# A change to a kernel

A Trainium2 kernel in Tile. Each change is traced through the code before it is run; then its result is given, and at the end why.

## The inputs

From the reference program:

~~~python
kernel_name = 'mk_conv_attn_hybrid_d2_conv_nchw128_669fd6'
~~~

The reference program's inputs, by name, type and shape:

~~~text
x: float32 [8, 128, 64, 64]
L0_conv_w_off: float32 [27, 128, 3, 3]
L0_conv_b_off: float32 [27]
L0_conv_weight: float32 [128, 128, 3, 3]
L0_conv_bias: float32 [128]
L1_attn_W_in: float32 [128, 512]
L1_attn_W_delta: float32 [256, 256]
L1_attn_W_B: float32 [256, 256]
L1_attn_W_C: float32 [256, 256]
L1_attn_W_out: float32 [256, 128]
L1_attn_A: float32 [256, 256]
L1_attn_D: float32 [256]
L1_ffn_router_w: float32 [128, 8]
L1_ffn_router_b: float32 [8]
L1_ffn_expert_w: float32 [8, 128, 128]
L1_ffn_expert_b: float32 [8, 128]
~~~

## The kernel

This version passes the check below.

~~~python
from contextlib import ExitStack
import concourse.bass as bass
import concourse.tile as tile
from concourse import mybir
from concourse._compat import with_exitstack
from concourse.masks import make_identity
FP = mybir.dt.float32
BF = mybir.dt.bfloat16
I32 = mybir.dt.int32
AF = mybir.ActivationFunctionType
ALU = mybir.AluOpType
AX = mybir.AxisListType
P = 128
IMG = 64
NPIX = IMG * IMG
NT = NPIX // P
TAPS = 9
PADW = IMG + 2
CELLS = IMG + 1
NCELL = CELLS * CELLS
DIN = 256
NH = 2
NEXP = 8
QI = 8
BL = 16
CH = 2
NCH = BL // CH
CT = CH * QI
GD = 14
NG = 19
GCOL = 20 * CT
RROW = GD * GCOL
KR = 9 * GD
PAIRS = ((0, 2), (1, 3), (5, 7), (4, 6))
QP = 3
REC = 5 * TAPS
BODY = 32
NBLOCK = NPIX // BL
NSLOT = 12
LAG = 3
CONV_AT = 76
LOADS = 52
@with_exitstack
def kernel_body(
    ctx: ExitStack,
    tc: tile.TileContext,
    x: bass.AP,
    w_off: bass.AP,
    b_off: bass.AP,
    w_conv: bass.AP,
    b_conv: bass.AP,
    w_in: bass.AP,
    w_delta: bass.AP,
    w_b: bass.AP,
    w_c: bass.AP,
    w_out: bass.AP,
    a_t: bass.AP,
    router_w: bass.AP,
    router_b: bass.AP,
    expert_w: bass.AP,
    expert_b: bass.AP,
    out: bass.AP,
):
    nc = tc.nc
    NB = x.shape[0]
    const = ctx.enter_context(tc.tile_pool(name="const", bufs=1))
    dram = ctx.enter_context(
        tc.tile_pool(name="dram", bufs=1, space=bass.MemoryType.DRAM)
    )
    ident = const.tile([P, P], FP, name="ident")
    make_identity(nc, ident)
    ones1 = const.tile([1, P], FP, name="ones1")
    nc.gpsimd.memset(ones1, 1.0)
    rank = const.tile([P, NEXP], FP, name="rank")
    nc.gpsimd.iota(
        rank, pattern=[[-1, NEXP]], base=NEXP,
        channel_multiplier=0, allow_small_or_imprecise_dtypes=True,
    )
    wconv_sb = const.tile([P, TAPS, P], FP, name="wconv_sb")
    nc.scalar.dma_start(out=wconv_sb, in_=w_conv)
    win_sb = const.tile([P, 2 * DIN], FP, name="win_sb")
    nc.sync.dma_start(out=win_sb, in_=w_in)
    wdelta_sb = const.tile([P, 2, 19 * GD + 32], FP, name="wdelta_sb")
    nc.vector.memset(wdelta_sb, 0.0)
    nc.scalar.dma_start(
        out=wdelta_sb[:, :, :DIN], in_=w_delta.rearrange("(k p) d -> p k d", p=P)
    )
    wb_sb = const.tile([P, 2, DIN], FP, name="wb_sb")
    nc.sync.dma_start(out=wb_sb, in_=w_b.rearrange("(k p) n -> p k n", p=P))
    wc_sb = const.tile([P, 2, DIN], FP, name="wc_sb")
    nc.scalar.dma_start(out=wc_sb, in_=w_c.rearrange("(k p) n -> p k n", p=P))
    wout_sb = const.tile([P, 2, P], FP, name="wout_sb")
    nc.sync.dma_start(out=wout_sb, in_=w_out.rearrange("(k p) c -> p k c", p=P))
    rw_sb = const.tile([P, NEXP], FP, name="rw_sb")
    nc.sync.dma_start(out=rw_sb, in_=router_w)
    ew_sb = const.tile([P, NEXP * P], FP, name="ew_sb")
    nc.scalar.dma_start(
        out=ew_sb.rearrange("p (e c) -> p e c", e=NEXP),
        in_=expert_w.rearrange("e d c -> d e c"),
    )
    eb_sb = const.tile([NEXP, P], FP, name="eb_sb")
    nc.sync.dma_start(out=eb_sb, in_=expert_b)
    bconv_sb = const.tile([1, P], FP, name="bconv_sb")
    nc.sync.dma_start(out=bconv_sb, in_=b_conv.unsqueeze(0))
    rb_sb = const.tile([P, NEXP], FP, name="rb_sb")
    nc.sync.dma_start(out=rb_sb, in_=router_b.partition_broadcast(P))
    alhs = const.tile([P, NG, DIN], BF, name="alhs")
    nc.vector.memset(alhs, 0.0)
    table = dram.tile([NB * NCELL, 4 * P], FP, name="table")
    xl = dram.tile([NB, P, NPIX + 2 * BL], FP, name="xl")
    recs = dram.tile([NB, NPIX + 2 * BL, REC], FP, name="recs")
    adr = dram.tile([DIN, 3, DIN], BF, name="adr")
    pr = [dram.tile([3, 3, QI // 2, 2, 2, BL, DIN], BF, name=f"pr{k}") for k in range(2)]
    rz = [
        dram.tile([GD, 9 * NCH * RROW + GCOL], BF, name=f"rz{k}") for k in range(2)
    ]
    def prepare():
        with tc.tile_pool(name="pre", bufs=1) as pre, tc.tile_pool(
            name="preps", bufs=2, space=bass.MemoryType.PSUM
        ) as pps:
            a_sb = pre.tile([P, NH, DIN], FP, name="a_sb")
            nc.sync.dma_start(out=a_sb, in_=a_t.rearrange("(h p) d -> p h d", p=P))
            at = pre.tile([P, 2, DIN], FP, name="at")
            for k in range(2):
                tp = pps.tile([P, 512], FP, name="tp")
                for h in range(NH):
                    nc.tensor.transpose(
                        tp[:, P * h : P * h + P], a_sb[:, h, P * k : P * k + P], ident
                    )
                nc.scalar.copy(at[:, k, :], tp[:, :DIN])
            ap = pre.tile([P, 2, 3, DIN], BF, name="ap")
            for j in range(3):
                nc.vector.tensor_copy(ap[:, :, j, :], at)
                if j < 2:
                    nc.vector.tensor_sub(at, at, ap[:, :, j, :])
            for k in range(2):
                nc.sync.dma_start(out=adr[P * k : P * k + P], in_=ap[:, k])
            full = GD * (NG - 1)
            body = adr[:full].rearrange("(g q) i n -> q g i n", q=GD)
            for i in range(3):
                for j in range(3):
                    r0 = 3 * i + j
                    nc.sync.dma_start(
                        out=alhs[r0 : KR : 9, : NG - 1, :], in_=body[:, :, i, :]
                    )
                    nc.scalar.dma_start(
                        out=alhs[r0 : 9 * (DIN - full) : 9, NG - 1, :],
                        in_=adr[full:, i, :],
                    )
            zr = pre.tile([GD * 8, 9 * RROW + GCOL // 8], BF, name="zr")
            nc.vector.memset(zr, 0.0)
            for k in range(2):
                nc.sync.dma_start(
                    out=rz[k].rearrange("q (r x) -> (q r) x", r=8), in_=zr
                )
            zf = pre.tile([P, 512], FP, name="zf")
            nc.vector.memset(zf, 0.0)
            for b in range(NB):
                nc.sync.dma_start(out=xl[b, :, NPIX:], in_=zf[:, : 2 * BL])
                nc.scalar.dma_start(out=recs[b, NPIX:, :], in_=zf[: 2 * BL, :REC])
            tab = table.rearrange("(b y x) (q c) -> b y x q c", x=CELLS, y=CELLS, q=4)
            for b in range(NB):
                for q in range(4):
                    dy, dx = divmod(q, 2)
                    nc.sync.dma_start(
                        out=tab[b, dy * IMG, :, q, :], in_=zf[:CELLS, :P]
                    )
                    nc.scalar.dma_start(
                        out=tab[b, :, dx * IMG, q, :], in_=zf[:CELLS, :P]
                    )
    def rstd_of(pool, var, shape, eps, name):
        s = pool.tile(shape, FP, name=f"{name}_s")
        nc.vector.tensor_scalar(s, var, eps, None, ALU.add)
        nc.scalar.activation(s, s, AF.Sqrt)
        r = pool.tile(shape, FP, name=f"{name}_r")
        nc.vector.reciprocal(r, s)
        return r
    def images():
        with ExitStack() as es:
            one = es.enter_context(tc.tile_pool(name="one", bufs=1))
            big = es.enter_context(tc.tile_pool(name="big", bufs=1))
            small = es.enter_context(tc.tile_pool(name="small", bufs=1))
            vp = es.enter_context(tc.tile_pool(name="vp", bufs=3))
            ps = es.enter_context(
                tc.tile_pool(name="ps", bufs=2, space=bass.MemoryType.PSUM)
            )
            gavg = one.tile([P, P], FP, name="gavg")
            nc.gpsimd.memset(gavg, 0.25)
            nc.gpsimd.affine_select(
                out=gavg, in_=gavg, compare_op=ALU.is_ge, fill=0.0, base=0,
                pattern=[[-4, 32], [0, 4]], channel_multiplier=1,
            )
            nc.gpsimd.affine_select(
                out=gavg, in_=gavg, compare_op=ALU.is_ge, fill=0.0, base=3,
                pattern=[[4, 32], [0, 4]], channel_multiplier=-1,
            )
            basey = one.tile([P, NT, 3, 3], FP, name="basey")
            basex = one.tile([P, NT, 3, 3], FP, name="basex")
            for r in range(2):
                rows = slice(64 * r, 64 * r + 64)
                nc.gpsimd.iota(
                    basey[rows], pattern=[[2, NT], [1, 3], [0, 3]], base=r - 1,
                    channel_multiplier=0, allow_small_or_imprecise_dtypes=True,
                )
                nc.gpsimd.iota(
                    basex[rows], pattern=[[0, NT], [0, 3], [1, 3]], base=-1,
                    channel_multiplier=1, allow_small_or_imprecise_dtypes=True,
                )
            woff_sb = one.tile([P, TAPS, 27], FP, name="woff_sb")
            nc.sync.dma_start(out=woff_sb, in_=w_off)
            boff_sb = one.tile([27, 1], FP, name="boff_sb")
            nc.sync.dma_start(out=boff_sb, in_=b_off.unsqueeze(1))
            first = one.tile([P, 1], FP, name="first")
            nc.vector.memset(first, float(CELLS + 1))
            with tc.For_i(0, NB, 1) as b:
                image(b, big, small, vp, ps, gavg, basey, basex, woff_sb, boff_sb, first)
    def image(b, big, small, vp, ps, gavg, basey, basex, woff_sb, boff_sb, first):
        xb = big.tile([P, NPIX], FP, name="xb")
        src = x[bass.ds(b, 1)].rearrange("o c n -> c (o n)")
        stats = small.tile([P, 8, 6], FP, name="stats")
        for i in range(8):
            cols = slice(512 * i, 512 * i + 512)
            (nc.sync if i % 2 == 0 else nc.scalar).dma_start(
                out=xb[:, cols], in_=src[:, cols]
            )
            nc.vector.bn_stats(stats[:, i, :], xb[:, cols])
        nc.scalar.dma_start(
            out=xl[bass.ds(b, 1), :, :NPIX].rearrange("o c n -> c (o n)"), in_=xb
        )
        mv = small.tile([P, 2], FP, name="mv")
        nc.vector.bn_aggr(mv, stats.rearrange("p a b -> p (a b)"))
        gm_ps = ps.tile([P, 512], FP, tag="pa", name="gm_ps")
        nc.tensor.matmul(gm_ps[:, 0:1], gavg, mv[:, 0:1], start=True, stop=True)
        gmean = small.tile([P, 1], FP, name="gmean")
        nc.vector.tensor_copy(gmean, gm_ps[:, 0:1])
        dev = small.tile([P, 1], FP, name="dev")
        nc.vector.tensor_sub(dev, mv[:, 0:1], gmean)
        var2 = small.tile([P, 1], FP, name="var2")
        nc.vector.scalar_tensor_tensor(var2, dev, dev, mv[:, 1:2], ALU.mult, ALU.add)
        gv_ps = ps.tile([P, 512], FP, tag="pb", name="gv_ps")
        nc.tensor.matmul(gv_ps[:, 0:1], gavg, var2, start=True, stop=True)
        grstd = rstd_of(small, gv_ps[:, 0:1], [P, 1], 1e-5, "g")
        xpad = big.tile([P, PADW, PADW], FP, name="xpad")
        nc.gpsimd.memset(xpad[:, 0, :], 0.0)
        nc.gpsimd.memset(xpad[:, PADW - 1, :], 0.0)
        nc.gpsimd.memset(xpad[:, 1 : PADW - 1, 0], 0.0)
        nc.gpsimd.memset(xpad[:, 1 : PADW - 1, PADW - 1], 0.0)
        xn = big.tile([P, NPIX], FP, name="xn")
        for i in range(4):
            cols = slice(1024 * i, 1024 * i + 1024)
            nc.vector.tensor_scalar(
                xn[:, cols], xb[:, cols], gmean, grstd, ALU.subtract, ALU.mult
            )
            nc.gpsimd.tensor_copy(
                xpad[:, 1 + 16 * i : 17 + 16 * i, 1 : 1 + IMG],
                xn[:, cols].rearrange("p (y x) -> p y x", x=IMG),
            )
        tab = table.rearrange("(b y x) (q c) -> b y x q c", x=CELLS, y=CELLS, q=4)
        xtok = big.tile([P, NT, P], FP, name="xtok")
        for i in range(NT // 4):
            tp = ps.tile([P, 4, P], FP, tag="pa", name="tp")
            for k in range(4):
                t = 4 * i + k
                nc.tensor.transpose(tp[:, k, :], xn[:, P * t : P * t + P], ident)
            if i % 2 == 0:
                nc.scalar.copy(xtok[:, 4 * i : 4 * i + 4, :], tp)
            else:
                nc.vector.tensor_copy(xtok[:, 4 * i : 4 * i + 4, :], tp)
            for q in range(4):
                dy, dx = divmod(q, 2)
                for r in range(2):
                    y0 = 8 * i + r - dy + 1
                    (nc.sync if r == 0 else nc.scalar).dma_start(
                        out=tab[
                            bass.ds(b, 1), y0 : y0 + 7 : 2, 1 - dx : 1 - dx + IMG, q, :
                        ].rearrange("o y x c -> x (o y) c"),
                        in_=xtok[64 * r : 64 * r + 64, 4 * i : 4 * i + 4, :],
                    )
        om = big.tile([P, NT, 27], FP, name="om")
        for i in range(NT // 4):
            op = ps.tile([P, 512], FP, tag="pb", name="op")
            for tap in range(TAPS):
                kh, kw = divmod(tap, 3)
                nc.tensor.matmul(
                    op[:27, :],
                    woff_sb[:, tap, :],
                    xpad[:, 8 * i + kh : 8 * i + kh + 8, kw : kw + IMG],
                    start=(tap == 0),
                    stop=(tap == TAPS - 1),
                )
            om_t = vp.tile([27, 512], FP, name="om_t")
            nc.vector.tensor_scalar(om_t, op[:27, :], boff_sb, None, ALU.add)
            omp = ps.tile([P, 4, 27], FP, tag="pa", name="omp")
            for k in range(4):
                nc.tensor.transpose(
                    omp[:, k, :], om_t[:, P * k : P * k + P], ident[:27, :27]
                )
            nc.scalar.copy(om[:, 4 * i : 4 * i + 4, :], omp)
        def tmp(name):
            return small.tile([P, NT, TAPS], FP, name=name)
        def cell(base, lo, name):
            pos = tmp(f"pos{name}")
            nc.vector.tensor_tensor(
                pos, om[:, :, lo : lo + TAPS],
                base.rearrange("p t a b -> p t (a b)"), ALU.add,
            )
            nc.vector.tensor_scalar(pos, pos, -1.0, float(IMG), ALU.max, ALU.min)
            whole = small.tile([P, NT, TAPS], I32, name=f"whole{name}")
            nc.vector.tensor_copy(whole, pos)
            low = tmp(f"low{name}")
            nc.vector.tensor_copy(low, whole)
            over = tmp(f"over{name}")
            nc.vector.tensor_tensor(over, low, pos, ALU.is_gt)
            nc.vector.tensor_sub(low, low, over)
            nc.vector.tensor_scalar(low, low, float(IMG - 1), None, ALU.min)
            nc.vector.tensor_sub(pos, pos, low)
            return low, pos
        ylow, wy = cell(basey, 0, "y")
        xlow, wx = cell(basex, TAPS, "x")
        idxf = tmp("idxf")
        nc.vector.tensor_scalar(idxf, ylow, float(CELLS), first, ALU.mult, ALU.add)
        nc.vector.tensor_add(idxf, idxf, xlow)
        rec = small.tile([P, NT, REC], FP, name="rec")
        nc.vector.tensor_copy(rec.bitcast(I32)[:, :, :TAPS], idxf)
        nc.vector.tensor_scalar(first, first, float(NCELL), None, ALU.add)
        msk = tmp("msk")
        nc.scalar.activation(msk, om[:, :, 18:27], AF.Exp, scale=-1.0)
        nc.vector.tensor_scalar(msk, msk, 1.0, None, ALU.add)
        nc.vector.reciprocal(msk, msk)
        wq = rec[:, :, TAPS:].rearrange("p t (k q) -> p t k q", q=4)
        cy, cx = tmp("cy"), tmp("cx")
        nc.vector.tensor_scalar(cy, wy, -1.0, 1.0, ALU.mult, ALU.add)
        nc.vector.tensor_scalar(cx, wx, -1.0, 1.0, ALU.mult, ALU.add)
        nc.vector.tensor_mul(cy, cy, msk)
        nc.vector.tensor_mul(wy, wy, msk)
        nc.vector.tensor_mul(wq[:, :, :, 0], cy, cx)
        nc.vector.tensor_mul(wq[:, :, :, 1], cy, wx)
        nc.vector.tensor_mul(wq[:, :, :, 2], wy, cx)
        nc.vector.tensor_mul(wq[:, :, :, 3], wy, wx)
        nc.sync.dma_start(
            out=recs[bass.ds(b, 1), :NPIX, :].rearrange("o (t p) x -> p (o t) x", p=P),
            in_=rec,
        )
    prepare()
    images()
    fix = ctx.enter_context(tc.tile_pool(name="fix", bufs=1))
    one = ctx.enter_context(tc.tile_pool(name="wk1", bufs=1))
    two = ctx.enter_context(tc.tile_pool(name="wk2", bufs=2))
    psf = ctx.enter_context(
        tc.tile_pool(name="psf", bufs=1, space=bass.MemoryType.PSUM)
    )
    def several(n, shape, dt, name):
        return [fix.tile(shape, dt, name=f"{name}{k}") for k in range(n)]
    et = several(2, [P, CH, QI, NH, DIN], FP, "et")
    mt = several(4, [P, 2, NH, DIN], FP, "mt")
    md = fix.tile([P, 2, NH, DIN], FP, name="md")
    ht = several(QP, [P, 2, NH, DIN], FP, "ht")
    rt = several(2, [KR, RROW], BF, "rt")
    uu = several(2, [P, 2, 2, CH, DIN], BF, "uu")
    zc = several(2, [P, NH * QI * CH + 2, 32], FP, "zc")
    ctt = several(2, [P, NH, P], FP, "ctt")
    dlt = several(2, [P, DIN], FP, "dlt")
    szt = several(2, [P, DIN], FP, "szt")
    qt = several(2, [P, 1], FP, "qt")
    ttt = several(4, [P, P], FP, "ttt")
    tnt = fix.tile([P, P], FP, name="tnt")
    ud = psf.tile([P, 2, NH, DIN], FP, name="ud")
    up = psf.tile([P, 2, NH, DIN], FP, name="up")
    yp = psf.tile([P, 512], FP, name="yp")
    banks = [psf.tile([P, 512], FP, name=f"bank{k}") for k in range(3)]
    for k in range(2):
        nc.vector.memset(uu[k], 0.0)
        nc.gpsimd.memset(zc[k], 0.0)
    held = [None]
    def take():
        while held[0] is not None:
            yield 1
        held[0] = banks.pop(0)
        return held[0]
    def free():
        banks.append(held[0])
        held[0] = None
    class Work:
        def __init__(self):
            self.threads = []
        def add(self, gen, at=0):
            self.threads.append([gen, at])
        def step(self, slot):
            for t in list(self.threads):
                if t[1] <= slot:
                    n = next(t[0], None)
                    if n is None:
                        self.threads.remove(t)
                    else:
                        t[1] = slot + n
        def shift(self, n):
            for t in self.threads:
                t[1] -= n
    def parts(ps_in, dst):
        nc.scalar.copy(dst(0), ps_in)
        yield LAG
        nc.vector.tensor_sub(ps_in, ps_in, dst(0))
        yield 2
        nc.scalar.copy(dst(1), ps_in)
        yield LAG
        nc.vector.tensor_sub(dst(2), ps_in, dst(1))
    def norm(pool, src, dst, name):
        st = pool.tile([P, 6], FP, name=f"{name}_st")
        nc.vector.bn_stats(st, src)
        yield 1
        mv = pool.tile([P, 2], FP, name=f"{name}_mv")
        nc.vector.bn_aggr(mv, st)
        v = pool.tile([P, 1], FP, name=f"{name}_v")
        nc.vector.tensor_scalar(v, mv[:, 1:2], 1e-5, None, ALU.add)
        yield 1
        r = pool.tile([P, 1], FP, name=f"{name}_r")
        nc.vector.tensor_scalar(
            r.bitcast(I32), v.bitcast(I32), 1, None, ALU.logical_shift_right
        )
        nc.vector.tensor_scalar(
            r.bitcast(I32), r.bitcast(I32), -1.0, float(0x5F3759DF), ALU.mult, ALU.add
        )
        u = pool.tile([P, 1], FP, name=f"{name}_u")
        f = 1.0
        for _ in range(3):
            yield 1
            nc.vector.tensor_scalar(u, v, r, r, ALU.mult, ALU.mult)
            nc.vector.tensor_scalar(r, u, -3.0 / (f * f), r, ALU.add, ALU.mult)
            f = -f * f * f / 2
        yield 1
        nc.vector.tensor_scalar(r, r, f, None, ALU.mult)
        nc.vector.tensor_scalar(u, mv[:, 0:1], r, -1.0, ALU.mult, ALU.mult)
        yield 2
        nc.scalar.activation(dst, src, AF.Identity, bias=u, scale=r)
        yield 3
    def halves(ps_out, pairs):
        n = len(pairs)
        for i, (lhs, rhs) in enumerate(pairs):
            nc.tensor.matmul(ps_out, lhs, rhs, start=(i == 0), stop=(i == n - 1))
            if i == n - 1 or i % 2 == 1 or ps_out.free_size() > P:
                yield 1
    def conv(b0, l0, kt):
        rec = two.tile([P, REC], FP, name="rec")
        for b in range(QI):
            nc.sync.dma_start(
                out=rec[BL * b : BL * b + BL],
                in_=recs[b0 + b, bass.ds(l0, BL), :],
            )
        xt = one.tile([P, QI, BL], FP, name="xt")
        nc.sync.dma_start(
            out=xt,
            in_=xl[b0 : b0 + QI, :, bass.ds(l0, BL)].rearrange("b c l -> c b l"),
        )
        yield LOADS
        vt = one.tile([P, TAPS + 1, P], FP, tag="bulk", name="vt")
        gs, ws = {}, {}
        def gather(j):
            g = two.tile([P, 4 * P], FP, name="g", bufs=4)
            nc.gpsimd.indirect_dma_start(
                out=g,
                out_offset=None,
                in_=table,
                in_offset=bass.IndirectOffsetOnAxis(
                    ap=rec.bitcast(I32)[:, j : j + 1], axis=0
                ),
            )
            gs[j] = g
        for j in range(2):
            gather(j)
            yield 4
        for j in range(TAPS):
            if j + 2 < TAPS:
                gather(j + 2)
                yield 1
            g = gs.pop(j)
            w = two.tile([P, 4 * P], FP, name="w")
            for q in range(4):
                c0 = TAPS + 4 * j + q
                nc.scalar.activation(
                    w[:, P * q : P * q + P], g[:, P * q : P * q + P], AF.Copy,
                    scale=rec[:, c0 : c0 + 1],
                )
                yield 1
            yield 1
            wk = yield from take()
            for q in range(4):
                nc.tensor.matmul(
                    wk[:, :P], w[:, P * q : P * q + P], ident,
                    start=(q == 0), stop=(q == 3),
                )
                if q == 1:
                    yield 1
            nc.scalar.copy(vt[:, j, :], wk[:, :P])
            free()
            yield 1
        wk = yield from take()
        yield from halves(
            wk[:, :P],
            [(xt.rearrange("p b l -> p (b l)"), ident), (ones1, bconv_sb)]
            + [(vt[:, tap, :], wconv_sb[:, tap, :]) for tap in range(TAPS)],
        )
        nc.scalar.copy(ttt[kt], wk[:, :P])
        free()
        yield 4
        tn = one.tile([P, P], FP, name="tn")
        yield from norm(one, ttt[kt], tn, "t")
        wk = yield from take()
        nc.tensor.transpose(wk[:, :P], tn, ident)
        nc.scalar.copy(tnt, wk[:, :P])
        free()
    def project(k):
        wk = yield from take()
        nc.tensor.matmul(wk[:, :DIN], tnt, win_sb[:, :DIN], start=True, stop=True)
        yield 1
        nc.tensor.matmul(wk[:, DIN:], tnt, win_sb[:, DIN:], start=True, stop=True)
        xs = one.tile([P, DIN], FP, name="xs")
        nc.scalar.copy(xs, wk[:, :DIN])
        yield 1
        nc.scalar.activation(wk[:, :DIN], wk[:, DIN:], AF.Tanh, scale=0.5)
        yield 1
        z = one.tile([P, DIN], FP, name="z")
        nc.scalar.mul(z, wk[:, DIN:], 0.5)
        yield LAG
        nc.vector.scalar_tensor_tensor(
            szt[k], wk[:, :DIN], 1.0, z, ALU.add, ALU.mult
        )
        free()
        yield 1
        wk = yield from take()
        for h in range(2):
            nc.tensor.matmul(
                wk[:, P * h : P * h + P], win_sb[:, P * h : P * h + P], tnt,
                start=True, stop=True,
            )
            yield 1
        xst = one.tile([P, 2, P], FP, name="xst")
        nc.scalar.copy(xst, wk[:, :DIN].rearrange("p (a b) -> p a b", a=2))
        free()
        yield 3
        wk = yield from take()
        yield from halves(
            wk[:, :DIN], [(xst[:, h, :], wdelta_sb[:, h, :DIN]) for h in range(2)]
        )
        nc.scalar.copy(dlt[k], wk[:, :DIN])
        yield 1
        dpt = one.tile([P, 3, DIN], BF, name="dpt")
        yield from parts(wk[:, :DIN], lambda j: dpt[:, j, :])
        free()
        for p in range(QI // 2):
            for i in range(3):
                nc.sync.dma_start(
                    out=pr[k].rearrange("i j p w b l n -> i p w (b l) j n")[i, p, 1],
                    in_=dpt[32 * p : 32 * p + 32],
                )
        yield 1
        dst = one.tile([P, 3, NCH, 5, CT], BF, name="dst")
        xlb = xst.rearrange("p h (b l) -> p h l b", b=QI)
        for g0 in range(0, 5, 2):
            n = min(2, 5 - g0)
            wk = yield from take()
            for gg in range(n):
                for h in range(2):
                    for a in range(4):
                        d0 = GD * min(5 * a + g0 + gg, 19)
                        nc.tensor.matmul(
                            wk[32 * a : 32 * a + 32, P * gg : P * gg + P],
                            wdelta_sb[:, h, d0 : d0 + 32], xlb[:, h],
                            start=(h == 0), stop=(h == 1),
                        )
                    yield 1
            yield from parts(
                wk[:, : P * n].rearrange("p (g c t) -> p c g t", g=n, c=NCH),
                lambda j: dst[:, j, :, g0 : g0 + n, :],
            )
            free()
            yield 1
        for a in range(4):
            for i in range(3):
                c0 = 3 * i * NCH * RROW
                c1 = c0 + 3 * NCH * RROW
                nc.sync.dma_start(
                    out=rz[k][:, c0:c1].rearrange("q (m x) -> q m x", x=RROW)[
                        :, :, 5 * a * CT : 5 * a * CT + 5 * CT
                    ],
                    in_=dst[32 * a : 32 * a + GD].rearrange("q j c g t -> q (j c) (g t)"),
                )
        yield 1
        wk = yield from take()
        yield from halves(
            wk[:, :DIN], [(xst[:, h, :], wb_sb[:, h, :]) for h in range(2)]
        )
        yield LAG
        nc.vector.tensor_mul(wk[:, :DIN], wk[:, :DIN], xs)
        yield 1
        bx = one.tile([P, DIN], FP, name="bx")
        nc.scalar.copy(bx, wk[:, :DIN])
        yield 1
        bpt = one.tile([P, 3, DIN], BF, name="bpt")
        yield from parts(wk[:, :DIN], lambda j: bpt[:, j, :])
        free()
        for p in range(QI // 2):
            for j in range(3):
                nc.sync.dma_start(
                    out=pr[k].rearrange("i j p w b l n -> j p w (b l) i n")[j, p, 0],
                    in_=bpt[32 * p : 32 * p + 32],
                )
        yield 1
        wk = yield from take()
        for hn in range(NH):
            for h in range(2):
                nc.tensor.matmul(
                    wk[:, P * hn : P * hn + P], wc_sb[:, h, P * hn : P * hn + P],
                    xst[:, h, :], start=(h == 0), stop=(h == 1),
                )
            yield 1
        nc.scalar.copy(ctt[k], wk[:, :DIN].rearrange("p (a b) -> p a b", a=NH))
        free()
        yield 1
        wk = yield from take()
        yield from halves(
            wk[:, :DIN], [(xst[:, h, :], wc_sb[:, h, :]) for h in range(2)]
        )
        yield LAG
        nc.vector.tensor_mul(wk[:, :DIN], wk[:, :DIN], bx)
        yield 1
        nc.vector.tensor_reduce(qt[k], wk[:, :DIN], AX.X, ALU.add)
        free()
    def behind(b0, l0, k, kt):
        nc.vector.scalar_tensor_tensor(
            yp[:, :DIN], dlt[k], qt[k], yp[:, :DIN], ALU.mult, ALU.add
        )
        yield 1
        y = one.tile([P, DIN], FP, name="y")
        nc.vector.tensor_mul(y, yp[:, :DIN], szt[k])
        yield 1
        wk = yield from take()
        for h in range(2):
            nc.tensor.transpose(
                wk[:, P * h : P * h + P], y[:, P * h : P * h + P], ident
            )
        yt = one.tile([P, DIN], FP, name="yt")
        nc.scalar.copy(yt, wk[:, :DIN])
        free()
        yield 3
        wk = yield from take()
        yield from halves(
            wk[:, :P],
            [(ident, ttt[kt])]
            + [(yt[:, P * h : P * h + P], wout_sb[:, h, :]) for h in range(2)],
        )
        t2 = one.tile([P, P], FP, name="t2")
        nc.scalar.copy(t2, wk[:, :P])
        free()
        yield LAG
        tn2 = one.tile([P, P], FP, name="tn2")
        yield from norm(one, t2, tn2, "m")
        wk = yield from take()
        nc.tensor.transpose(wk[:, :P], tn2, ident)
        tn2t = one.tile([P, P], FP, name="tn2t")
        nc.scalar.copy(tn2t, wk[:, :P])
        free()
        yield 3
        wk = yield from take()
        nc.tensor.matmul(wk[:, :NEXP], tn2t, rw_sb, start=True, stop=True)
        yield LAG
        pr_, hit = wk[:, :NEXP], wk[:, NEXP : 2 * NEXP]
        top, at = wk[:, 16:18], wk[:, 18:20]
        sm, mx = wk[:, 20:21], wk[:, 21:22]
        mask = one.tile([P, 2, NEXP], FP, name="mask")
        nc.vector.tensor_add(pr_, pr_, rb_sb)
        nc.vector.tensor_reduce(mx, pr_, AX.X, ALU.max)
        nc.vector.tensor_scalar(pr_, pr_, mx, None, ALU.subtract)
        yield 2
        nc.scalar.activation(pr_, pr_, AF.Exp)
        yield LAG
        nc.vector.tensor_reduce(sm, pr_, AX.X, ALU.add)
        nc.vector.reciprocal(sm, sm)
        yield 1
        nc.vector.tensor_scalar(pr_, pr_, sm, None, ALU.mult)
        yield 1
        for kk in range(2):
            nc.vector.tensor_reduce(top[:, kk : kk + 1], pr_, AX.X, ALU.max)
            nc.vector.scalar_tensor_tensor(
                hit, pr_, top[:, kk : kk + 1], rank, ALU.is_equal, ALU.mult
            )
            yield 1
            nc.vector.tensor_reduce(at[:, kk : kk + 1], hit, AX.X, ALU.max)
            nc.vector.tensor_scalar(
                mask[:, kk, :], hit, at[:, kk : kk + 1], None, ALU.is_equal
            )
            yield 1
            if kk == 0:
                nc.vector.scalar_tensor_tensor(
                    pr_, mask[:, 0, :], -2.0, pr_, ALU.mult, ALU.add
                )
        nc.vector.tensor_reduce(sm, top, AX.X, ALU.add)
        nc.vector.reciprocal(sm, sm)
        yield 1
        nc.vector.tensor_scalar(top, top, sm, None, ALU.mult)
        nc.vector.tensor_scalar(hit, mask[:, 0, :], top[:, 0:1], None, ALU.mult)
        yield 1
        gate = one.tile([P, NEXP], FP, name="gate")
        nc.vector.scalar_tensor_tensor(
            gate, mask[:, 1, :], top[:, 1:2], hit, ALU.mult, ALU.add
        )
        free()
        yield 2
        se = one.tile([P, NEXP, P], FP, name="se")
        for hf in range(4):
            wk = yield from take()
            nc.tensor.matmul(
                wk[:, :DIN], tn2t, ew_sb[:, DIN * hf : DIN * hf + DIN],
                start=True, stop=True,
            )
            for j in range(2):
                ex = 2 * hf + j
                nc.scalar.activation(
                    se[:, ex, :], wk[:, P * j : P * j + P], AF.Copy,
                    scale=gate[:, ex : ex + 1],
                )
                if j == 1:
                    free()
                yield 1
        wk = yield from take()
        nc.tensor.transpose(wk[:NEXP, :P], gate, ident)
        gt = one.tile([NEXP, P], FP, name="gt")
        nc.scalar.copy(gt, wk[:NEXP, :P])
        free()
        yield 3
        wk = yield from take()
        yield from halves(
            wk[:, :P],
            [(t2, ident), (eb_sb, gt)] + [(se[:, ex, :], ident) for ex in range(NEXP)],
        )
        ot = one.tile([P, P], FP, name="ot")
        nc.scalar.copy(ot, wk[:, :P])
        free()
        nc.sync.dma_start(
            out=out[b0 : b0 + QI, :, bass.ds(l0, BL)].rearrange("b c l -> c b l"),
            in_=ot.rearrange("p (b l) -> p b l", b=QI),
        )
    def load_r(k, c):
        nc.sync.dma_start(
            out=rt[c % 2],
            in_=rz[k].rearrange("q x -> (q x)")[: KR * NCH * RROW].rearrange(
                "(p c x) -> p c x", p=KR, c=NCH
            )[:, c, :],
        )
    def load_u(k, c):
        for p in range(QI // 2):
            nc.sync.dma_start(
                out=uu[c % 2][32 * p : 32 * p + 9].rearrange("r w b l n -> r (w b) (l n)"),
                in_=pr[k].rearrange("i j p w b l n -> p (i j) (w b) (l n)")[
                    p, :, :, CH * DIN * c : CH * DIN * c + CH * DIN
                ],
            )
    def copy_c(k, c):
        nc.scalar.copy(
            zc[c % 2].rearrange("p s x -> p (s x)")[:, 31 : 31 + 32 * NH * QI * CH].rearrange(
                "p (s x) -> p s x", x=32
            )[:, :, 0].rearrange("p (m l) -> p m l", l=CH),
            ctt[k].rearrange("p h (b c l) -> p (h b) c l", b=QI, l=CH)[:, :, c, :],
        )
    def decay(c, g):
        n = min(GD, DIN - GD * g)
        ps = banks.pop(0)
        rv = rt[c % 2].rearrange("p (q g t) -> p q g t", q=GD, t=CT)[:, :n, g, :]
        for h in range(NH):
            nc.tensor.matmul(
                ps[:, n * CT * h : n * CT * h + n * CT].rearrange(
                    "p (q t) -> p q t", q=n
                ),
                alhs[:KR, g, P * h : P * h + P], rv, start=True, stop=True,
            )
        nc.scalar.activation(
            et[c % 2][:, :, :, :, GD * g : GD * g + n].rearrange(
                "p l b h d -> p h (l b) d"
            ),
            ps[:, : 2 * n * CT].rearrange("p (h d t) -> p h t d", h=NH, d=n),
            AF.Exp,
        )
        banks.append(ps)
    def unit(c, lo, p):
        for h in range(NH):
            for r, b in enumerate(PAIRS[p]):
                rows = slice(32 * (b // 2), 32 * (b // 2) + 9)
                nc.tensor.matmul(
                    (up if p < QP else ud)[:, r, h],
                    uu[c % 2][rows, 0, b % 2, lo, P * h : P * h + P],
                    uu[c % 2][rows, 1, b % 2, lo, :], start=True, stop=True,
                )
    def buf(j, p):
        return mt[(QP * j + p) % 4] if p < QP else md
    def product(j, c, lo, p):
        (nc.gpsimd if p < QP else nc.vector).tensor_tensor(
            buf(j, p), et[c % 2][:, lo, PAIRS[p][0] : PAIRS[p][1] + 1 : 2],
            ht[p] if p < QP else ud, ALU.mult,
        )
    def add(j, p):
        if p < QP:
            nc.vector.tensor_tensor(ht[p], buf(j, p), up, ALU.add)
        else:
            nc.vector.tensor_tensor(ud, md, ud, ALU.add)
    def contract(j, c, lo, pairs):
        l = j % BL
        for h in range(NH):
            for r in range(2):
                for p in pairs:
                    b = PAIRS[p][r]
                    s0 = 32 * (CH * (QI * h + b) + lo) + 31 - (BL * (b % 2) + l)
                    nc.tensor.matmul(
                        yp[32 * (b // 2) : 32 * (b // 2) + 32, :DIN],
                        zc[c % 2].rearrange("p s x -> p (s x)")[:, s0 : s0 + 32],
                        buf(j, p)[:, r, h, :],
                        start=(l == 0 and h == 0 and b % 2 == 0),
                        stop=(l == BL - 1 and h == NH - 1 and b % 2 == 1),
                    )
    def after(k, c, n):
        return ((k + (c + n) // NCH) % 2, (c + n) % NCH)
    last = []
    def scan_block(s, work):
        k = s % 2
        for c in range(NCH):
            for lo in range(CH):
                j0 = CH * c + lo
                j = BL * s + j0
                if lo == 0:
                    load_u(*after(k, c, 1))
                    load_r(*after(k, c, 2))
                for p in range(2):
                    product(j, c, lo, p)
                for sl in range(NSLOT):
                    g = NSLOT * lo + sl
                    if g < NG:
                        decay((c + 1) % NCH, g)
                    work(NSLOT * j0 + sl)
                    if sl == 0:
                        product(j, c, lo, 3)
                        if last:
                            contract(*last.pop())
                        product(j, c, lo, 2)
                    elif sl == 1:
                        unit(c, lo, 0)
                    elif sl == 3:
                        unit(c, lo, 3)
                        add(j, 0)
                    elif sl == 5:
                        contract(j, c, lo, (0, 3))
                        add(j, 3)
                    elif sl == 6:
                        unit(c, lo, 1)
                    elif sl == 7:
                        add(j, 1)
                        if lo == 0:
                            copy_c(*after(k, c, 1))
                    elif sl == 9:
                        unit(c, lo, 2)
                    elif sl == 11:
                        add(j, 2)
                        last.append((j, c, lo, (1, 2)))
    def run(gen):
        for _ in gen:
            pass
    for b0 in range(0, NB, QI):
        run(conv(b0, 0, 0))
        run(project(0))
        run(conv(b0, BL, 1))
        for p in range(QP):
            nc.vector.memset(ht[p], 0.0)
        nc.vector.memset(ud, 0.0)
        load_r(0, 0)
        load_r(0, 1)
        load_u(0, 0)
        copy_c(0, 0)
        for g in range(NG):
            decay(0, g)
        with tc.For_i(0, NBLOCK * BL, BODY * BL) as i0:
            with tc.manual_schedule():
                work = Work()
                for s in range(BODY):
                    work.add(project(1 - s % 2))
                    work.add(conv(b0, i0 + BL * (s + 2), (s + 2) % 4), CONV_AT - LOADS)
                    scan_block(s, work.step)
                    assert not [t for t in work.threads]
                    work.threads.insert(
                        0, [behind(b0, i0 + BL * s, s % 2, s % 4), 2]
                    )
                contract(*last.pop())
                run(work.threads[0][0])
def kernel(
    x, L0_conv_w_off, L0_conv_b_off, L0_conv_weight, L0_conv_bias,
    L1_attn_W_in, L1_attn_W_delta, L1_attn_W_B, L1_attn_W_C, L1_attn_W_out,
    L1_attn_A, L1_attn_D,
    L1_ffn_router_w, L1_ffn_router_b, L1_ffn_expert_w, L1_ffn_expert_b,
):
    import numpy as np
    import concourse.bacc as bacc
    from concourse.bass_utils import run_bass_kernel_spmd
    arrays = {
        "x": x.reshape(x.shape[0], P, NPIX),
        "w_off": L0_conv_w_off.transpose(1, 2, 3, 0).reshape(P, TAPS, 27),
        "b_off": L0_conv_b_off,
        "w_conv": L0_conv_weight.transpose(1, 2, 3, 0).reshape(P, TAPS, P),
        "b_conv": L0_conv_bias,
        "w_in": L1_attn_W_in,
        "w_delta": L1_attn_W_delta,
        "w_b": L1_attn_W_B,
        "w_c": L1_attn_W_C,
        "w_out": L1_attn_W_out,
        "a_t": L1_attn_A.T,
        "router_w": L1_ffn_router_w,
        "router_b": L1_ffn_router_b,
        "expert_w": L1_ffn_expert_w,
        "expert_b": L1_ffn_expert_b,
    }
    arrays = {f"in_{k}": np.ascontiguousarray(v) for k, v in arrays.items()}
    nc = bacc.Bacc("TRN2", target_bir_lowering=False, num_devices=1)
    args = [
        nc.dram_tensor(k, v.shape, mybir.dt.from_np(v.dtype), kind="ExternalInput").ap()
        for k, v in arrays.items()
    ]
    args.append(
        nc.dram_tensor("out_0", (x.shape[0], P, NPIX), FP, kind="ExternalOutput").ap()
    )
    with tile.TileContext(nc) as tc:
        kernel_body(tc, *args)
    r = run_bass_kernel_spmd(nc, [arrays], core_ids=[0])
    return r.results[0]["out_0"].reshape(x.shape)
~~~

## The check

Each version is built for the chip and then run in the instruction-level simulator with its race detector on. The run must end, and the outputs must be finite and agree with the reference within bounds. A version can fail by a data race, a semaphore race, a deadlock, NaN or inf, wrong values, a read of memory that it has not written, or a refusal by the build. The simulator fills memory that was never written with NaN and refuses most reads of bytes that still belong to an earlier tile. Tile gives a tile its slot at its first write; tiles of one tag take their slots in the order in which the code first writes them, while other ready work may be reordered; a deadlock over slots is found when the kernel is built.

## Change 1, to the kernel above

~~~diff
--- before.py
+++ after.py
@@ -452,7 +452,7 @@
             in_=xl[b0 : b0 + QI, :, bass.ds(l0, BL)].rearrange("b c l -> c b l"),
         )
         yield LOADS
-        vt = one.tile([P, TAPS + 1, P], FP, tag="bulk", name="vt")
+        vt = one.tile([P, TAPS, P], FP, name="vt")
         gs, ws = {}, {}
         def gather(j):
             g = two.tile([P, 4 * P], FP, name="g", bufs=4)
@@ -468,31 +468,41 @@
         for j in range(2):
             gather(j)
             yield 4
-        for j in range(TAPS):
+        v = one.tile([P, 3, P], FP, name="v")
+        for j in range(TAPS + 1):
             if j + 2 < TAPS:
                 gather(j + 2)
                 yield 1
-            g = gs.pop(j)
-            w = two.tile([P, 4 * P], FP, name="w")
+            if j < TAPS:
+                g = gs.pop(j)
+                ws[j] = two.tile([P, 4 * P], FP, name="w")
             for q in range(4):
-                c0 = TAPS + 4 * j + q
-                nc.scalar.activation(
-                    w[:, P * q : P * q + P], g[:, P * q : P * q + P], AF.Copy,
-                    scale=rec[:, c0 : c0 + 1],
-                )
+                if j < TAPS:
+                    c0 = TAPS + 4 * j + q
+                    nc.scalar.activation(
+                        ws[j][:, P * q : P * q + P], g[:, P * q : P * q + P], AF.Copy,
+                        scale=rec[:, c0 : c0 + 1],
+                    )
+                if q == 2 and j > 0:
+                    nc.vector.tensor_reduce(
+                        v[:, (j - 1) % 3, :],
+                        ws.pop(j - 1).rearrange("p (q c) -> p c q", q=4), AX.X, ALU.add,
+                    )
+                if q < 3 or j < TAPS:
+                    yield 1
+            if j > 0 and j % 3 == 0:
+                yield 2
+                wk = yield from take()
+                for t in range(3):
+                    nc.tensor.transpose(wk[:, P * t : P * t + P], v[:, t, :], ident)
+                    if t < 2:
+                        yield 1
+                nc.scalar.copy(
+                    vt[:, j - 3 : j, :], wk[:, : 3 * P].rearrange("p (t c) -> p t c", t=3)
+                )
+                free()
                 yield 1
-            yield 1
-            wk = yield from take()
-            for q in range(4):
-                nc.tensor.matmul(
-                    wk[:, :P], w[:, P * q : P * q + P], ident,
-                    start=(q == 0), stop=(q == 3),
-                )
-                if q == 1:
-                    yield 1
-            nc.scalar.copy(vt[:, j, :], wk[:, :P])
-            free()
-            yield 1
+        yield 3
         wk = yield from take()
         yield from halves(
             wk[:, :P],
@@ -705,18 +715,19 @@
         )
         free()
         yield 2
-        se = one.tile([P, NEXP, P], FP, name="se")
+        acc = one.tile([P, P], FP, name="acc")
         for hf in range(4):
             wk = yield from take()
             nc.tensor.matmul(
                 wk[:, :DIN], tn2t, ew_sb[:, DIN * hf : DIN * hf + DIN],
                 start=True, stop=True,
             )
+            yield LAG
             for j in range(2):
                 ex = 2 * hf + j
-                nc.scalar.activation(
-                    se[:, ex, :], wk[:, P * j : P * j + P], AF.Copy,
-                    scale=gate[:, ex : ex + 1],
+                nc.vector.scalar_tensor_tensor(
+                    acc, wk[:, P * j : P * j + P], gate[:, ex : ex + 1],
+                    t2 if ex == 0 else acc, ALU.mult, ALU.add,
                 )
                 if j == 1:
                     free()
@@ -730,7 +741,7 @@
         wk = yield from take()
         yield from halves(
             wk[:, :P],
-            [(t2, ident), (eb_sb, gt)] + [(se[:, ex, :], ident) for ex in range(NEXP)],
+            [(acc, ident), (eb_sb, gt)],
         )
         ot = one.tile([P, P], FP, name="ot")
         nc.scalar.copy(ot, wk[:, :P])
@@ -780,15 +791,16 @@
             AF.Exp,
         )
         banks.append(ps)
-    def unit(c, lo, p):
+    def unit(c, lo, pairs):
         for h in range(NH):
-            for r, b in enumerate(PAIRS[p]):
-                rows = slice(32 * (b // 2), 32 * (b // 2) + 9)
-                nc.tensor.matmul(
-                    (up if p < QP else ud)[:, r, h],
-                    uu[c % 2][rows, 0, b % 2, lo, P * h : P * h + P],
-                    uu[c % 2][rows, 1, b % 2, lo, :], start=True, stop=True,
-                )
+            for p in pairs:
+                for r, b in enumerate(PAIRS[p]):
+                    rows = slice(32 * (b // 2), 32 * (b // 2) + 9)
+                    nc.tensor.matmul(
+                        (up if p < QP else ud)[:, r, h],
+                        uu[c % 2][rows, 0, b % 2, lo, P * h : P * h + P],
+                        uu[c % 2][rows, 1, b % 2, lo, :], start=True, stop=True,
+                    )
     def buf(j, p):
         return mt[(QP * j + p) % 4] if p < QP else md
     def product(j, c, lo, p):
@@ -835,26 +847,25 @@
                         decay((c + 1) % NCH, g)
                     work(NSLOT * j0 + sl)
                     if sl == 0:
-                        product(j, c, lo, 3)
                         if last:
                             contract(*last.pop())
                         product(j, c, lo, 2)
-                    elif sl == 1:
-                        unit(c, lo, 0)
+                    elif sl == 2:
+                        unit(c, lo, (0, 3))
                     elif sl == 3:
-                        unit(c, lo, 3)
                         add(j, 0)
                     elif sl == 5:
                         contract(j, c, lo, (0, 3))
                         add(j, 3)
                     elif sl == 6:
-                        unit(c, lo, 1)
+                        unit(c, lo, (1,))
                     elif sl == 7:
                         add(j, 1)
                         if lo == 0:
                             copy_c(*after(k, c, 1))
                     elif sl == 9:
-                        unit(c, lo, 2)
+                        product(j + 1, c + (lo + 1) // CH, (lo + 1) % CH, 3)
+                        unit(c, lo, (2,))
                     elif sl == 11:
                         add(j, 2)
                         last.append((j, c, lo, (1, 2)))
@@ -874,6 +885,7 @@
         copy_c(0, 0)
         for g in range(NG):
             decay(0, g)
+        product(0, 0, 0, 3)
         with tc.For_i(0, NBLOCK * BL, BODY * BL) as i0:
             with tc.manual_schedule():
                 work = Work()
~~~

### Trace

**Step 1. The diff, hunk by hunk.**
- conv, `vt`: [P, 10, P] with tag "bulk" becomes [P, 9, P] with its own name, in pool `one`.
- conv, tap loop: a new tile `v` [P, 3, P]; `w` is held in `ws` for one more trip; four accumulating matmuls per tap become one `tensor_reduce` on VectorE, with three transposes per three taps into one held bank.
- behind: `se` and its ScalarE scaling become `acc`, accumulated on VectorE from PSUM; `yield LAG` is added under a held bank; the last matmul group shrinks to two pairs.
- unit: takes a tuple of pairs, with `h` outermost.
- scan_block: `unit` for pairs 0 and 3 moves to slot 2; pair 3's product moves to slot 9 of the previous step.
- Before the loop: `product(0, 0, 0, 3)`.

**Step 2. Do the conv indices cover every tap?** `for j in range(TAPS + 1)` gives j = 0..9.
- j = 0 writes w[0] only.
- j = 1 writes w[1]; at q = 2 it reduces w[0] into v[0].
- j = 3 reduces w[2] into v[2], then transposes into `vt[:, 0:3]`.
- j = 4 reuses v[0]; the transposes that read it come earlier in the code, so Tile orders the write after them.
- j = 9 skips `gs.pop` and the activations, reduces w[8] into v[2], and fills `vt[:, 6:9]`.

All nine taps are written before `halves` reads them.

**Step 3. Values and legality of the reduce.** `"p (q c) -> p c q"` puts the four corners innermost, so AX.X sums them for 128 channels in fp32, SBUF to SBUF. The old product `w.T @ ident`, summed over q, is the transpose of that sum. The transposes fill 384 of the bank's 512 columns, with fp32 in and out. Equal up to rounding.

**Step 4. Can `w`, with two buffers, deadlock?** w[j+1] is first written at trip j+1, q = 0. w[j-1] was last read at trip j, q = 2, earlier in the code. That reduce needs activations of trip j-1 and, to write `v`, transposes that come earlier in the code. No cycle. For `g`, at most j, j+1 and j+2 are live in four buffers. `v` and `acc` are new names in `one`; the norms use `t_v` and `m_v`, so no tag meets another.

**Step 5. Space.** Per partition: vt −512 B, v +1536 B, se −4096 B, acc +512 B. The sum falls.

**Step 6. behind.** `acc = wk*gate + t2` for ex = 0, and then `+ acc`. One PSUM input (`wk`), one SBUF tensor and a [P,1] SBUF scalar; the PSUM page of the Trainium skill allows VectorE one PSUM tensor input, which this keeps. The in-place `acc` matches element for element. The first write reads t2, so `acc` is never read unwritten. At the end `(acc, ident)` transposes t2 plus the gated experts, and `(eb_sb, gt)` adds the bias. Same sum.

**Step 7. Does `assert not [t for t in work.threads]` still hold?** A block has 192 slots (0..191), and behind now holds a bank for three more slots per `hf`. Order in a slot is behind (B), project (P), conv (C).
- P holds 0–6. B tries at 4 and gets 7. P holds 7–9; B holds 10–12; P holds 12–23.
- P's d-groups hold 24–36 and 37–49; B gets its transpose at 37 between them.
- B's router holds 50–66. P's third group holds 66–76.
- B hf0 77–81; P's W_B part 81–96; B hf1 97–101; P's ctt 101–103; B hf2 104–108; P's last part 108–114, and P ends.
- C gathers at 76, 80 and 84. Trips 0–3 end at 104; `yield 2` leads to 106; the bank is taken until 114. C flushes 114–116.
- B hf3 117–121, transpose of gate at 122, the last group at 125, ends at 126.
- C: trips 4–6 run 117–131, flush 134–136; trips 7–9 run 137–147, flush 150–152; `yield 3` leads to 156; `halves` to 162; `yield 4` to 166; the norm's eleven slots to 177, where the thread ends.

177 is below 191, so the assertion holds. After the last block, `run(work.threads[0][0])` drains B alone.

**Step 8. Do the shifted times break a hand-kept order?** behind reads `dlt`, `qt` and `yp` at slot 2 and `szt` at 3; project rewrites the same `szt[k]` at 6, `dlt[k]` at 14 and `qt[k]` at 114. The next contract into yp is at slot 5. `rz` is complete by 77, before `load_r` of the next block at 144; `pr` by 96, before 168; `ctt` by 103, before 175. `tnt` is last read at 8 and rewritten at 177. Every consumer stays in place.

**Step 9. Pair 3's early product.** At slot 9, `product(j + 1, c + (lo + 1) // CH, (lo + 1) % CH, 3)` writes `md` from et and `ud`.
- Is `ud` the state by then? `add(j, 3)` at slot 5 wrote `md + ud` into it; the next `unit` on ud is at slot 2 of the next step. Yes.
- Is `md` free? Both its readers, contract and `add(j, 3)`, are at slot 5.
- Is et ready? For lo = 0 it is the same chunk, lo = 1. For lo = 1 it is chunk c+1, whose last decay g = 18 falls at lo = 1, slot 6. At c = 7, index 8 % 2 = 0, and `decay((c + 1) % NCH, g)` wrote et[0].

**Step 10. The loop's edges.** The first trip finds md from `product(0, 0, 0, 3)`, after `decay(0, g)` and the memset of ud. The end of s = 31 leaves md for the next trip, from the right et and ud; `md` lives in `fix`, and the back edge is a full barrier. The last trip's extra product is unused; the next b0 rewrites md.

**Step 11. Row tiles and banks in `unit(c, lo, (0, 3))`.** Pair 0 uses rows 0 and 32 into up's r = 0 and r = 1; pair 3 uses rows 64 and 96 into ud's. One r is 2×256 fp32 = 2 KiB, one bank. Four row tiles hit four banks, and h = 1 returns each row tile to its own bank. The skill's PSUM page forbids different row tiles in one bank at once. Later pairs 1 and 2 share up's banks, but `add` on VectorE stands between units. h = 1's start clears bits, not h = 0's finished data.

**Step 12. Weighing.** No fault was found. The riskiest new access is the carried read of `ud` and et at slot 9 with lo = 1; it is closed by `if g < NG`, which ends decay at slot 6, and by `add(j, 3)` at slot 5. The slot budget is the second risk, with 14 slots to spare. The forecast is that the version passes.

Verdict before the run: it passes the check (chance of passing: 90 in 100).

### Result

The version passed the check. It also gave the right result on a Trainium2 chip.

## Why change 1 passed

A near version failed with a data race:

~~~text
PsumBankConflict: PSUM bank conflict (core 0): PE WRITE(up_676) and the earlier PE WRITE(up_676) both use PSUM bank 2, partitions 0-31, and nothing orders them: the earlier instruction is PE instruction #1292 and engine PE is only synchronized with PE instructions through #1280. PSUM collision: two Tensor Engine matmuls from different row tiles (stationary operands at SBUF partitions 0 and 32, tiling mode 32x128) write the same PSUM bank quadrant (partitions 0-127 and 0-127) without ordering. The PE array runs different row tiles of one tiling mode concurrently; on trn2 this is NRT error 1004 (PSUM_COLLISION) at 4 or more fp32 columns per matmul and silently wrong sums at 1-2 columns.
[cut]
~~~

From that version to this one (the hunks that bear on the fault; 9 others are left out):

~~~diff
--- before.py
+++ after.py
@@ -773,14 +759,11 @@
         )
     def load_u(k, c):
-        x0, x1 = CH * (P + DIN) * c, CH * (P + DIN) * (c + 1)
-        for r in range(2):
-            for h in range(NH):
-                t0 = 32 * (2 * r + h)
-                nc.sync.dma_start(
-                    out=uu[c % 2][t0 : t0 + 9].rearrange("m p l n -> m p (l n)"),
-                    in_=pr[k].rearrange("i j h r p l n -> h r (i j) p (l n)")[
-                        h, r, :, :, x0:x1
-                    ],
-                )
+        for p in range(QI // 2):
+            nc.sync.dma_start(
+                out=uu[c % 2][32 * p : 32 * p + 9].rearrange("r w b l n -> r (w b) (l n)"),
+                in_=pr[k].rearrange("i j p w b l n -> p (i j) (w b) (l n)")[
+                    p, :, :, CH * DIN * c : CH * DIN * c + CH * DIN
+                ],
+            )
     def copy_c(k, c):
         nc.scalar.copy(
@@ -809,12 +792,14 @@
         )
         banks.append(ps)
-    def unit(c, lo, p):
+    def unit(c, lo, pairs):
         for h in range(NH):
-            for r in range(2):
-                row = uu[c % 2][32 * (2 * r + h) : 32 * (2 * r + h) + 9, ROWS[p], lo]
-                nc.tensor.matmul(
-                    (up if p < QP else ud)[:, r, h], row[:, :P], row[:, P:],
-                    start=True, stop=True,
-                )
+            for p in pairs:
+                for r, b in enumerate(PAIRS[p]):
+                    rows = slice(32 * (b // 2), 32 * (b // 2) + 9)
+                    nc.tensor.matmul(
+                        (up if p < QP else ud)[:, r, h],
+                        uu[c % 2][rows, 0, b % 2, lo, P * h : P * h + P],
+                        uu[c % 2][rows, 1, b % 2, lo, :], start=True, stop=True,
+                    )
     def buf(j, p):
         return mt[(QP * j + p) % 4] if p < QP else md
~~~

It could most easily have broken in `unit`, whose matmuls for h = 0 and h = 1 follow each other on PE into one bank: each `r` of `up` is 2×256 fp32, 2 KiB. The line that keeps it right is `rows = slice(32 * (b // 2), 32 * (b // 2) + 9)`. The row tile depends on the batch alone, so both h of one r come from the same row tile. Pair 0 sends rows 0 and 32 to up's r = 0 and r = 1, and pair 3 sends rows 64 and 96 to ud's.

The near version took its operands at `32 * (2 * r + h)`, where its `load_u` had put them. For r = 0 that is row 0 at h = 0 and row 32 at h = 1, both into `up[:, 0]`. This is likely the pair in the message, which names operands at partitions 0 and 32 and one bank of `up_676`, with nothing between them but PE order.

The rule stands in the message and the skill's PSUM page: different row tiles may not write one bank and quadrant at the same time.

Pair 2 does come to up from rows 64 and 96 after pair 1's rows 0 and 32, but `add(j, 1)` on VectorE reads up between the two.

The trace in hindsight. The forecast was right. Step 11 decided it: it matched row tiles to banks for slot 2, noted that h = 1 returns each row tile to its own bank, and placed `add` between later pairs. The near version's failure is just what that step tested. Step 7's slots recount as written: project ends at 114, behind at 126, conv at 177, leaving 14 slots before 191. Steps 5, 8 and 9 also recount (for instance g = 18 at lo = 1, slot 6). The pass settles the open doubts over the early `product(j + 1, ...)` and over the loop's edges; the chip run gave the right result too.

To carry over. When matmuls on short contractions are regrouped, list for each one the start partition of its stationary operand and its PSUM bank. Two different row tiles of one tiling mode in one bank and quadrant need an ordering beyond PE queue order, such as a read by another engine between them.
